# A change to a kernel

A Trainium2 kernel in raw Bass. Each change is traced through the code before it is run; then its result is given, and at the end why.

## The inputs

From the reference program:

~~~python
kernel_name = 'mk_cond_resid_d2_seqx_r4_2562d1'
~~~

The reference program's inputs, by name, type and shape:

~~~text
x: float32 [64, 64, 512]
cond_2048: float32 [64, 512]
L0_cond_W_ih: float32 [512, 1536]
L0_cond_W_hh: float32 [512, 1536]
L0_cond_b_ih: float32 [1536]
L0_cond_b_hh: float32 [1536]
L1_cond_ada_w: float32 [512, 3072]
L1_cond_ada_b: float32 [3072]
L1_cond_qkv_w: float32 [512, 6144]
L1_cond_qkv_b: float32 [6144]
L1_cond_out_w: float32 [2048, 512]
L1_cond_out_b: float32 [512]
L1_cond_ffn_w1: float32 [512, 2048]
L1_cond_ffn_b1: float32 [2048]
L1_cond_ffn_w2: float32 [2048, 512]
L1_cond_ffn_b2: float32 [512]
~~~

## The kernel

This version passes the check below. Parts that the changes do not touch are left out, as marked.

~~~python
from contextlib import ExitStack
import concourse.bass as bass
from concourse import mybir
ALU = mybir.AluOpType
ACT = mybir.ActivationFunctionType
AX = mybir.AxisListType
F32 = mybir.dt.float32
F32R = mybir.dt.float32r
def gru_then_transformer(nc, x, cond, w_ih, w_hh, b_ih, b_hh, ada_w, ada_b, qkv_w, qkv_b,
                         out_w, out_b, ffn_w1, ffn_b1, ffn_w2, ffn_b2, out):
    B, T, D = x.shape
    P = 128
    KC = D // P
    GT = 1024
    kept = ExitStack()
    with kept:
        adaT = kept.enter_context(nc.sbuf_tensor("adaT", [P, 4, KC, B], F32))
        ident = kept.enter_context(nc.sbuf_tensor("ident", [P, P], F32))
        columns = kept.enter_context(nc.sbuf_tensor("columns", [P, 88], F32))
        xT = [kept.enter_context(nc.sbuf_tensor(f"xnT_{h}", [P, KC, GT], F32R)) for h in ("hi", "lo")]
        shared = [kept.enter_context(nc.sbuf_tensor(f"shared_{h}", [P, 3 * KC * D], F32R)) for h in ("hi", "lo")]
        res_dram = nc.dram_tensor("res_dram", [B, T, D], F32, kind="Internal").ap()
        gate_dram = nc.dram_tensor("gate_dram", [2, B, D], F32, kind="Internal").ap()
        recurrence(nc, x, cond, w_ih, w_hh, b_ih, b_hh, ada_w, ada_b, qkv_w, qkv_b, ffn_b1, res_dram, gate_dram,
                   adaT, ident, columns, xT, shared)
        transformer(nc, qkv_w, qkv_b, out_w, out_b, ffn_w1, ffn_w2, ffn_b2, res_dram, gate_dram, adaT,
                    ident, columns, xT, shared, out)
def weights_shared(shared):
    parts = [t[:, n:n + 2048].rearrange("p (k n) -> p k n", k=4) for t in shared for n in (0, 2048, 4096)]
    return parts[0:2], parts[2:4], parts[4:6]
def recurrence(nc, x, cond, w_ih, w_hh, b_ih, b_hh, ada_w, ada_b, qkv_w, qkv_b, ffn_b1, res_dram, gate_dram,
               adaT, ident, columns, xT, shared):
    B, T, D = x.shape
    P = 128
    KC = D // P
    G3 = 3 * D
    HD = D // 2
    PAIRS = T // 2
    R, N, Z = range(3)
    COL = {R: 0, N: 2 * D, Z: D}
    ADA_SLOT = {0: 0, 1: 1, 3: 2, 4: 3}
    SEQS = 16
    SLOT = T // 8
    SLOTS = T // SLOT
    EPS = 1e-6
    def slot_at(s, offset):
        j = (s - offset) // SLOT
        return j if (s - offset) % SLOT == 0 and 0 <= j < SLOTS - 1 else None
    ctx = ExitStack()
    with ctx:
        def sb(name, shape, dt=F32):
            return ctx.enter_context(nc.sbuf_tensor(name, shape, dt))
        def ps(name):
            return ctx.enter_context(nc.psum_tensor(name, [P, 512], F32))
        def sem(name):
            return ctx.enter_context(nc.semaphore(name))
        wih_hi, wih_lo = (t[:].rearrange("p (k n) -> p k n", k=KC) for t in shared)
        wq, wk, _ = weights_shared(shared)
        whh = sb("whh", [P, KC, G3])
        raw = sb("raw", [P, 6 * KC * D])
# ... lines 61 to 115 left out
        def wait(eng, s, value):
            if value > 0:
                eng.wait_ge(s, value)
        def fold(c):
            return slice(c * B, (c + 1) * B), slice(c * HD, (c + 1) * HD)
        ps_hT = [t[:, 0:P].rearrange("p (c b) -> p c b", c=2) for t in (ps_hT0, ps_gate[Z])]
        hT_v = hT[:].rearrange("p (c i) m -> p i c m", c=2)
        condT_v = condT[:].rearrange("p (c i) b -> p i c b", c=2)
        def slot_columns(t, j):
            return t[:].rearrange("p k (b t) -> p k t b", t=T)[:, :, j * SLOT:(j + 1) * SLOT, :]
        def slot_rows(a):
            return a[:].rearrange("p (k t b) -> p k t b", k=KC, b=SEQS)
        def qk_chunk(n):
            cols = slice(n % 2 * 256, (n % 2 + 1) * 256)
            first = (0, qkv_w.shape[1] // 3)[n // 2] + n % 2 * 256
            return (qkv_w[:, first:first + 256].rearrange("(k p) n -> p k n", p=P),
                    *(w[:, :, cols] for w in (wq, wk)[n // 2]))
        block = ctx.enter_context(nc.Block())
        @block.sync
        def _(sp):
            def load_res(p, d):
                for c in range(2):
                    parts, cols = fold(c)
                    sp.dma_start(x_res[d][parts, :], x[:, 2 * p + d, cols]).then_inc(s_xres[d], 16)
            def load_pair(p):
                for e in range(2):
                    sp.dma_start(x_pair[p % 2][e * B:(e + 1) * B, :], x[:, 2 * p + e, :]).then_inc(s_xpair[p % 2], 16)
            def load_slot(j, steps):
                for d in range(2):
                    sp.wait_ge(s_store[d], 32 * (j * SLOT + steps) // 2)
                wait(sp, s_ln_xn, j)
                for i in range(steps):
                    sp.dma_start(ln_x[i * SEQS:(i + 1) * SEQS, :], res_dram[0:SEQS, j * SLOT + i, :]).then_inc(s_ln_in, 16)
# ... lines 149 to 155 left out
            for c in range(2 * KC):
# ... lines 157 to 162 left out
                sp.dma_start(to[:, k], w[k * P:(k + 1) * P, :]).then_inc(s[k], 16)
                for tile, b, g, half in biases[3 * (c - 3):3 * (c - 2)] if c >= 3 else []:
                    first = COL[g] + half * HD
                    sp.dma_start(tile[fold(half)[0], :], b[first:first + HD].partition_broadcast(B))\
                        .then_inc(s_bias_in, 16)
            for first, rows, b in ((0, 24, ada_b), (24, 48, qkv_b), (72, 16, ffn_b1)):
                sp.dma_start(bias_rows[first:first + rows, :], b.rearrange("(r p) -> r p", p=P)).then_inc(s_rows, 16)
            for d in range(2):
                load_res(0, d)
# ... lines 172 to 174 left out
            for s in range(T):
# ... lines 176 to 180 left out
                if p + 1 < PAIRS:
                    load_res(p + 1, d)
                if d == 0 and p + 2 < PAIRS:
                    sp.wait_ge(s_xtr, p + 1)
                    load_pair(p + 2)
# ... lines 186 to 209 left out
        def _(pool):
# ... lines 211 to 220 left out
            def scale_of(j):
                pool.wait_ge(s_ln_mv, j + 1)
                nc.gpsimd.tensor_tensor(veps[:], mv[:, 1:2], eps[:], ALU.add).then_inc(s_ln_veps, 1)
                nc.gpsimd.tensor_tensor(less_mean[:], mv[:, 0:1], minus[:], ALU.mult).then_inc(s_ln_mean, 1)
                pool.wait_ge(s_ln_veps, j + 1)
                wait(pool, s_ln_xn, j)
                nc.gpsimd.tensor_tensor(rstd[:], veps[:], mhalf[:], ALU.pow).then_inc(s_ln_rstd, 1)
                pool.wait_ge(s_ln_rstd, j + 1)
                pool.wait_ge(s_ln_mean, j + 1)
                nc.gpsimd.tensor_tensor(shift_by[:], less_mean[:], rstd[:], ALU.mult).then_inc(s_ln_shift, 1)
            def add_bias(g, s):
                p, d = s // 2, s % 2
                pool.wait_ge(s_gi_raw[g], p + 1)
                gi = gi_r[p % 2][d] if g == R else (gi_n if g == N else gi_z)[d]
                bias = {R: bias_r, N: bias_n, Z: bias_z}[g]
                nc.gpsimd.tensor_tensor(gi[:], gi[:], bias[:], ALU.add).then_inc(s_gi[g], 1)
            def add_res(s):
                p, d = s // 2, s % 2
                pool.wait_ge(s_h, s + 1)
                pool.wait_ge(s_xres[d], 32 * (p + 1))
                wait(pool, s_store[d], 32 * p)
                nc.gpsimd.tensor_tensor(xh[d][:], x_res[d][:], h[d][:], ALU.add).then_inc(s_xh, 1)
# ... lines 243 to 245 left out
            for s in range(T):
# ... lines 247 to 256 left out
                add_bias(Z, s)
                if s % 2 == 1 and s + 1 < T:
                    pool.wait_ge(s_gi[Z], s + 1)
                    add_bias(R, s + 1)
# ... lines 261 to 268 left out
        def _(act):
            def take_hT(n):
                act.wait_ge(s_htr, 2 * n + 1)
                nc.scalar.copy(hT_v[:, 0], ps_hT[0]).then_inc(s_hT[0], 1)
            def take_xT():
                nc.scalar.copy(xT_hi[:], ps_xT[:].rearrange("p (k b) -> p k b", k=KC)).then_inc(s_xT_hi, 1)
            def take_gi(g, p):
                act.wait_ge(s_gi_mm, 3 * p + g + 1)
                for d in range(2):
                    half = slice(d * B, (d + 1) * B)
                    gi = gi_r[p % 2][d] if g == R else (gi_n if g == N else gi_z)[d]
                    for c in range(2):
                        last = nc.scalar.copy(gi[fold(c)[0], :], ps_gi[g][half, fold(c)[1]])
                last.then_inc(s_gi_raw[g], 1)
            act.wait_ge(s_xtr, 1)
# ... lines 284 to 292 left out
            def take_slot(j):
                act.wait_ge(s_ln_aff, j + 1)
                nc.scalar.copy(slot_columns(xT[0], j), slot_rows(ln_t)).then_inc(s_ln_hi, 1)
            def scale_slot(j):
                act.wait_ge(s_ln_shift, j + 1)
                wait(act, s_ln_T, j)
                nc.scalar.activation(ln_xn[:], ln_x[:], ACT.Identity, bias=shift_by[:], scale=rstd[:]).then_inc(s_ln_xn, 1)
# ... lines 300 to 332 left out
        def _(dve):
            def take_hT(n):
                dve.wait_ge(s_htr, 2 * n + 2)
                nc.vector.tensor_copy(hT_v[:, 1], ps_hT[1]).then_inc(s_hT[1], 1)
            def take_xT_lo():
                nc.vector.tensor_tensor(xT_lo[:], ps_xT[:].rearrange("p (k b) -> p k b", k=KC),
                                        xT_hi[:].bitcast(F32), ALU.subtract).then_inc(s_xT_lo, 1)
            def take_ada(i):
                nc.vector.scalar_tensor_tensor(
                    out=adaT[:, ADA_SLOT[i]], in0=ps_ada[i][:, 0:KC * B].rearrange("p (k b) -> p k b", k=KC),
                    scalar=float(i in (1, 4)), in1=adab_col[:, i, :].unsqueeze(2).broadcast_to([P, KC, B]),
                    op0=ALU.add, op1=ALU.add).then_inc(s_ada, 1)
            def moments(j):
                dve.wait_ge(s_ln_in, 16 * (SLOT * (j + 1) + (2 if j == SLOTS - 1 else 0)))
                nc.vector.bn_stats(stat[:], ln_x[:]).then_inc(s_ln_moments, 1)
                dve.wait_ge(s_ln_moments, j + 1)
                dve.nop(nofuse=True)
                wait(dve, s_ln_shift, j)
                nc.vector.bn_aggr(mv[:], stat[:]).then_inc(s_ln_mv, 1)
            def ada_term(i):
                return adaT[:, i, :, 0:SEQS].unsqueeze(2).broadcast_to([P, KC, SLOT, SEQS])
            def slot_factor(j):
                dve.wait_ge(s_ln_T, j + 1)
                wait(dve, s_ln_lo, j)
                nc.vector.tensor_tensor(slot_rows(ln_t), slot_rows(ps_xT), ada_term(1), ALU.mult).then_inc(s_ln_scaled, 1)
            def slot_shift(j):
                dve.wait_ge(s_ln_scaled, j + 1)
                nc.vector.tensor_tensor(slot_rows(ln_t), slot_rows(ln_t), ada_term(0), ALU.add).then_inc(s_ln_aff, 1)
            def slot_low(j):
                dve.wait_ge(s_ln_hi, j + 1)
                nc.vector.tensor_tensor(slot_columns(xT[1], j), slot_rows(ln_t), slot_columns(xT[0], j).bitcast(F32),
                                        ALU.subtract).then_inc(s_ln_lo, 1)
            def lower_qk(n):
                _, hi, lo = qk_chunk(n)
                dve.wait_ge(s_qk_hi, n + 1)
                nc.vector.tensor_tensor(lo, raw_qk[n].rearrange("p (k n) -> p k n", k=KC), hi.bitcast(F32), ALU.subtract)\
                    .then_inc(s_qk_lo, 1)
# ... lines 370 to 379 left out
            for s in range(T):
# ... lines 381 to 386 left out
                if j is not None:
                    moments(j)
                if d == 0 and p + 1 < PAIRS:
                    dve.wait_ge(s_xT_hi, p + 2)
                    take_xT_lo()
# ... lines 392 to 444 left out
            slot_low(SLOTS - 1)
        @block.tensor
        def _(pe):
            def turn_h(d):
                for i, to in enumerate((ps_hT0, ps_gate[Z])):
                    nc.tensor.transpose(to[:, 0:P], h[d][:, i * P:(i + 1) * P], ident[:]).then_inc(s_htr, 1)
            def turn_x(p):
                pe.wait_ge(s_xpair[p % 2], 32 * (p // 2 + 1))
                for k in range(KC):
                    last = nc.tensor.transpose(ps_xT[:, k * P:(k + 1) * P], x_pair[p % 2][:, k * P:(k + 1) * P], ident[:])
                last.then_inc(s_xtr, 1)
            def project_x(g, ks):
                for k in ks:
                    for n, (a, w) in enumerate(((xT_hi, wih_hi), (xT_hi, wih_lo), (xT_lo, wih_hi))):
                        last = nc.tensor.matmul(ps_gi[g][:], a[:, k, :], w[:, k, COL[g]:COL[g] + D],
                                                start=(k == 0 and n == 0), stop=(k == KC - 1 and n == 2))
                if ks[-1] == KC - 1:
                    last.then_inc(s_gi_mm, 1)
            def project_slice(g, k):
                for c in range(2):
                    first = COL[g] + c * HD
                    last = nc.tensor.matmul(ps_gate[g][fold(c)[0], 0:HD], hT[:, k, :], whh[:, k, first:first + HD],
                                            start=(k == 0), stop=(k == KC - 1))
                return last
            def project_h(g, s):
                for k in (0, 2, 1, 3):
                    if g == R and k < 2:
                        pe.wait_ge(s_hT[k], s + 1)
                    if g == N and k == 0 and s == 2:
                        pe.wait_ge(s_cols, 1)
                    last = project_slice(g, k)
                last.then_inc(s_gate, 1)
            def first_gates():
                pe.wait_ge(s_hT[0], 1)
                pe.wait_ge(s_hT[1], 1)
                pe.wait_ge(s_condT, 2)
                for k in range(KC):
                    pe.wait_ge(s_whh[k], 16)
                    for g in (R, N, Z):
                        last = project_slice(g, k)
                        if k == KC - 1:
                            last.then_inc(s_gate, 1)
            def project_cond(i):
                pe.wait_ge(s_ada_raw[i], 16)
                for c in range(KC):
                    for k in range(KC):
                        for half in range(2):
                            at = c * P + half * B
                            last = nc.tensor.matmul(ps_ada[i][half * B:(half + 1) * B, c * B:(c + 1) * B],
                                                    ada_raw[:, i, k, at:at + B], condT[:, k, :],
                                                    start=(k == 0), stop=(k == KC - 1))
                last.then_inc(s_ada_mm, 1)
            def project_gates(ks):
                for k in ks:
                    for n, i in enumerate((2, 5)):
                        last = nc.tensor.matmul(ps_ada[i][n * B:(n + 1) * B, :], condT[:, k, :], ada_raw[:, i, k, :],
                                                start=(k == 0), stop=(k == KC - 1))
                if ks[-1] == KC - 1:
                    last.then_inc(s_ada_mm, 1)
            def turn_slot(j):
                pe.wait_ge(s_ln_xn, j + 1)
                for k in range(KC):
                    last = nc.tensor.transpose(ps_xT[:, k * P:(k + 1) * P], ln_xn[:, k * P:(k + 1) * P], ident[:])
                last.then_inc(s_ln_T, 1)
            pe.wait_ge(s_ident, 1)
# ... lines 510 to 519 left out
            for s in range(T):
                p, d = s // 2, s % 2
                last = p == PAIRS - 1
                if d == 0 and not last:
                    pe.wait_ge(s_xT_lo, p + 1)
                    if s in (8, 10):
# ... lines 526 to 535 left out
                if s == 1:
                    pe.wait_ge(s_hn, 2)
                    pe.wait_ge(s_rows, 48)
                    nc.tensor.transpose(ps_gate[N][:, 0:88], bias_rows[:], ident[0:88, 0:88]).then_inc(s_rowsT, 1)
                if s in (7, 9):
                    pe.wait_ge(s_xT_lo, p + 2)
# ... lines 542 to 561 left out
                if s + 1 < T:
                    pe.wait_ge(s_h, s + 1)
                    turn_h(d)
                if not last and d == 0:
                    pe.wait_ge(s_gi_raw[N], p + 1)
                    project_x(N, [0, 1])
# ... lines 568 to 573 left out
def transformer(nc, qkv_w, qkv_b, out_w, out_b, ffn_w1, ffn_w2, ffn_b2, res_dram, gate_dram, adaT,
                ident, columns, xT, shared, out):
    B, T, D = res_dram.shape
    P = 128
    KC = D // P
    H, DH = 16, 128
    HQ = 4
    QUADS = H // HQ
    GT = 1024
    HALF = GT // 2
    GROUPS = B * T // GT
    TILES = GT // P
    PAIRS = TILES // 2
    INNER = H * DH
    W = HQ * P
    SCALE = float(DH) ** -0.5
    EPS = 1e-6
    RAW = 3
    BANKS = 3
    FIN = 4
    LATE = TILES // 2
    VISITS = (0, 1, 2, 3, 2)
    HALVES = ((0, 0), (0, 1), (1, 0), (1, 1), (2, 0), (3, 0), (3, 1), (4, 1))
    BLOCKS = [(v, 2 * hf + mm) for v, hf in HALVES for mm in range(2)]
    QUARTERS = ((0, 0), (1, 0), (0, 1), (1, 1), (2, 0), (2, 1), (3, 0), (3, 1))
    rows = res_dram.rearrange("b t d -> (b t) d")
    out_rows = out.rearrange("b t d -> (b t) d")
    ORDER = ("gate", "norm", "scale", "shift", "lturn", "halve")
    def ln_slots(g, which, tiles):
        stages = [([[("gate", g, which, t)]] if which == 2 else []) +
                  [[("norm", g, which, t)], [("scale", g, which, t)],
                   [("lturn", g, which, t), ("shift", g, which, t)], [("halve", g, which, t)]] for t in tiles]
        slots = [[] for _ in range(len(tiles) + len(stages[0]) - 1)]
        for i, tile in enumerate(stages):
            for n, stage in enumerate(tile):
                slots[i + n] += stage
        return [sorted(x, key=lambda st: -ORDER.index(st[0])) for x in slots]
    def mix(units, *sides):
        sides = [list(s) for s in sides]
        for n, u in enumerate(units):
            yield u
            for s in sides:
                if s:
                    yield from s.pop(0)
        for s in sides:
            for slot in s:
                yield from slot
    def split(g, name, *parts):
        return [[("split", g, name, p)] for p in parts]
    def attention(g):
        prev = None
        for i, (v, hf) in enumerate(HALVES):
            new = i == 0 or HALVES[i - 1][0] != v
            for mm in range(2):
# ... lines 628 to 636 left out
                if prev:
                    yield ("lower", g, *prev)
                yield ("soft", g, v, m)
                side, late = [], []
                if new and mm == 0 and v and ahead:
                    side = [[]] + split(g, ("V", v), 0, 1)
                elif new and mm == 1:
                    side = split(g, ("O", v), 0, 1)
                if mm == 1 and i + 2 < len(HALVES) and HALVES[i + 2][0] != HALVES[i + 1][0]:
                    late = split(g, ("Q", HALVES[i + 2][0]), 0) + split(g, ("K", HALVES[i + 2][0]), 0)
                if mm == 0 and i + 1 < len(HALVES) and HALVES[i + 1][0] != v:
                    late = split(g, ("Q", HALVES[i + 1][0]), 1) + split(g, ("K", HALVES[i + 1][0]), 1)
                if i == 6 and mm == 1:
                    late = [[]] * 3 + split(g, ("V", 4), 0, 1)
                if i == 7:
# ... lines 652 to 657 left out
                else:
# ... lines 659 to 662 left out
                    yield from mix(outs, late)
                if new and i + 1 < len(HALVES) and mm == 1 and HALVES[i + 1][0] != v:
                    yield ("bv", g, HALVES[i + 1][0])
                elif not new and mm == 1 and i + 1 < len(HALVES):
                    yield ("bv", g, HALVES[i + 1][0])
                prev = (v, m)
        yield from [("gate", g, 2, 4), ("gate", g, 2, 5), ("pv", g, *prev), ("lower", g, *prev)]
    def ffn(g):
        last_group = g == GROUPS - 1
        def fp(f, hf):
            return [("Fp", g, f, hf, m) for m in range(HQ)]
        def fo(f, hf):
            return [("Fo", g, f, hf, i) for i in range(HQ)]
        def ln(t, *what):
            return [(w, g, 2, t) for w in what]
        def pairs(a, b):
            return [u for pair in zip(a, b) for u in pair]
# ... lines 680 to 699 left out
        yield from mix(pairs(fp(3, 1), fo(3, 0)), [x for slot in ln1[1:5] for x in (slot, [])], side)
# ... lines 701 to 707 left out
        side = split(g + 1, ("K", 0), 0) + split(g + 1, ("Q", 0), 1) + split(g + 1, ("K", 0), 1)
        yield from mix(fo(3, 1), ln1[5:], side)
        yield from first_projections(g + 1)
        for i in range(HQ):
            yield ("fin", g, LATE + i)
    def first_projections(g):
        yield from mix([("P", g, 0, j) for j in range(8)], ln_slots(g, 1, [4, 5, 6, 7]) if g else [],
                       [[]] * 3 + split(g, ("V", 0), 0) + [[]] + split(g, ("V", 0), 1))
        yield ("bv", g, 0)
    def all_steps():
        yield from first_projections(0)
        for g in range(GROUPS):
            yield from attention(g)
            yield from ffn(g)
    steps = list(all_steps())
    UNITS = ("P", "V", "O", "Fp", "Fo")
    place = {}
    taken = {"ACT": [], "DVE": []}
    def count_steps():
        seen = {}
        by_act = by_dve = 0
        for st in steps:
            kind = "unit" if st[0] in UNITS else st[0]
            place[st] = seen.get(kind, 0)
            seen[kind] = place[st] + 1
            if kind == "unit":
                by_act += st[0] in ("P", "Fp")
                by_dve += st[0] in ("V", "O", "Fo")
                taken["ACT"].append(by_act)
                taken["DVE"].append(by_dve)
    count_steps()
    unit_steps = [st for st in steps if st[0] in UNITS]
    ln_steps = [st for st in steps if st[0] == "norm"]
    ln2_place = {st: n for n, st in enumerate(st for st in ln_steps if st[2] == 2)}
    fp_place = {st: n for n, st in enumerate(st for st in unit_steps if st[0] == "Fp")}
    split_steps = [st for st in steps if st[0] == "split"]
    def ln_n(st):
        return place[("norm", *st[1:])]
    def ln2_n(g, t):
        return ln2_place[("norm", g, 2, t)]
    def half_visit(v, m):
        return HALVES.index((v, m // 2))
    def last_visit(t):
        return 3 if t < LATE else 4
    def last_tile(v):
        return LATE - 1 if v == 2 else TILES - 1
    def done(*unit):
        return place[unit] + 1
    ctx = ExitStack()
    with ctx:
        def sb(name, shape, dt=F32):
            return ctx.enter_context(nc.sbuf_tensor(name, shape, dt))
        def ps(name):
            return ctx.enter_context(nc.psum_tensor(name, [P, 512], F32))
        def sem(name):
            return ctx.enter_context(nc.semaphore(name))
        y = sb("y", [P, TILES, D])
        wq, wk, wv = weights_shared(shared)
        wo = [sb(f"wo_{h}", [P, KC, W], F32R) for h in ("hi", "lo")]
        raw = [sb(f"raw{i}", [P, 2 * W]) for i in range(RAW)]
        qT = [sb(f"qT{i}", [P, HQ, HALF]) for i in range(2)]
        kT = [sb(f"kT{i}", [P, HQ, HALF]) for i in range(2)]
        at = [sb(f"at_{h}", [P, 4, W], F32R) for h in ("hi", "lo")]
        v_sb = [sb(f"v{i}", [P, W]) for i in range(2)]
        soft = sb("soft", [P, 512])
        pT = sb("pT", [P, 512])
        row_max, row_sum, row_rec = (sb(n, [P, 8]) for n in ("row_max", "row_sum", "row_rec"))
        xr = [sb(f"xr{i}", [P, D]) for i in range(2)]
        gt = [sb(f"gt{i}", [P, D]) for i in range(2)]
        xn = [sb(f"xn{i}", [P, D]) for i in range(2)]
        tmp = sb("tmp", [P, D])
        stat, mv = sb("stat", [P, 6]), [sb(f"mv{i}", [P, 2]) for i in range(2)]
        eps, mhalf, minus, veps, less_mean = (sb(n, [P, 1]) for n in ("eps", "mhalf", "minus", "veps", "less_mean"))
        rstd, shift_by = ([sb(f"{n}{i}", [P, 1]) for i in range(2)] for n in ("rstd", "shift_by"))
        qkvb, f1b = columns[:, 24:24 + 3 * H], columns[:, 24 + 3 * H:24 + 4 * H]
        bv, ob, b2 = (sb(n, [P, D])[:] for n in ("bv", "ob", "b2"))
        F1_IN, F2_IN = (wq, wo, wv, wq), (wv, wq, wo, wv)
        ps_u = [ps(f"ps_u{i}") for i in range(BANKS)]
        ps_s, ps_pt, ps_ln = ps("ps_s"), ps("ps_pt"), ps("ps_ln")
        ps_pv = [ps(f"ps_pv{i}") for i in range(2)]
        s_unit, s_act_took, s_dve_took = sem("s_unit"), sem("s_act_took"), sem("s_dve_took")
        s_raw = [sem(f"s_raw{i}") for i in range(RAW)]
        s_w_hi, s_w_lo = sem("s_w_hi"), sem("s_w_lo")
        s_score, s_turned, s_head = sem("s_score"), sem("s_turned"), sem("s_head")
        s_max, s_less, s_exp, s_sum, s_rec, s_prob = (sem(f"s_{n}") for n in ("max", "less", "exp", "sum", "rec", "prob"))
        s_pT, s_at_hi, s_at_lo = sem("s_pT"), sem("s_at_hi"), sem("s_at_lo")
        s_hid_lo = sem("s_hid_lo")
        s_xr, s_gt = [sem(f"s_xr{i}") for i in range(2)], [sem(f"s_gt{i}") for i in range(2)]
        s_moments, s_mv, s_veps, s_less_mean, s_rstd, s_shift_by, s_xn = (
            sem(f"s_{n}") for n in ("moments", "mv", "veps", "less_mean", "rstd", "shift_by", "xn"))
        s_lnT, s_scaled, s_aff, s_xhi, s_xlo = (sem(f"s_{n}") for n in ("lnT", "scaled", "aff", "xhi", "xlo"))
        s_added, s_gated, s_x2, s_twice = sem("s_added"), sem("s_gated"), sem("s_x2"), sem("s_twice")
        s_kept = [sem(f"s_kept{i}") for i in range(2)]
        s_sum_here, s_gate_here = [sem(f"s_sum_here{i}") for i in range(FIN)], [sem(f"s_gate_here{i}") for i in range(FIN)]
        s_end_gated, s_end, s_stored = sem("s_end_gated"), sem("s_end"), sem("s_stored")
        s_const, s_bv, s_fill = sem("s_const"), sem("s_bv"), sem("s_fill")
        def wait(eng, s, value):
            if value > 0:
                eng.wait_ge(s, value)
        def wait_bank(eng, st):
            n = place[st] - BANKS
            if n < 0:
                return
            if unit_steps[n][0] in ("P", "Fp"):
                eng.wait_ge(s_act_took, taken["ACT"][n])
            else:
                eng.wait_ge(s_dve_took, taken["DVE"][n])
        def bank(st):
            return ps_u[place[st] % BANKS]
        def chunk(name, part):
            what, i = name
            cols = slice(part * 2 * P, (part + 1) * 2 * P)
            ks = slice(part * 2, part * 2 + 2)
            if what in ("Q", "K", "F1"):
                if what != "F1":
                    i = VISITS[i]
                w, at_col = {"Q": (qkv_w, i * W), "K": (qkv_w, INNER + i * W), "F1": (ffn_w1, i * W)}[what]
                src = w[:, at_col + part * 2 * P:at_col + (part + 1) * 2 * P].rearrange("(k p) n -> p k n", p=P)
                dst = F1_IN[i] if what == "F1" else wk if what == "K" else wq
                return src, [d[:, :, cols] for d in dst], KC
            if what == "V":
                w = qkv_w[:, 2 * INNER + VISITS[i] * W:2 * INNER + (VISITS[i] + 1) * W]
            elif what == "O":
                w = out_w[VISITS[i] * W:(VISITS[i] + 1) * W, :]
            else:
                w = ffn_w2[i * W:(i + 1) * W, :]
            dst = F2_IN[i] if what == "F2" else wv if what == "V" else wo
            return w.rearrange("(k p) n -> p k n", p=P)[:, ks, :], [d[:, ks, :] for d in dst], 2
        def region_read(g, name, part):
            what, i = name
            if what in ("Q", "K"):
                if i > 0:
                    return done("P", g, HALVES.index((i - 1, last_tile(i - 1) // LATE)), 4 * part + 3)
                if g == 0:
                    return 0
                return done("Fp", g - 1, 3, 1, 2 * part + 1) if what == "Q" else done("Fo", g - 1, 3, 0, HQ - 1)
            if what == "V":
                if i > 0:
                    return done("V", g, i - 1, last_tile(i - 1))
                return done("Fo", g - 1, 3, 1, HQ - 1) if g else 0
            if what == "O":
                if i > 0:
                    return done("O", g, i - 1, last_tile(i - 1))
                return done("Fo", g - 1, 2, 1, HQ - 1) if g else 0
            if what == "F1":
                return (done("P", g, len(HALVES) - 1, 4 * part + 3), done("O", g, len(VISITS) - 1, TILES - 1),
                        done("Fo", g, 0, 1, HQ - 1), done("Fo", g, 1, 1, HQ - 1))[i]
            return (done("V", g, len(VISITS) - 1, TILES - 1), done("Fp", g, 0, 1, HQ - 1),
                    done("Fp", g, 1, 1, HQ - 1), done("Fp", g, 2, 1, HQ - 1))[i]
        def chunk_ready(g, name, part):
            return place[("split", g, name, part)] + 1
        def ln_columns(t):
            return slice(t * P, (t + 1) * P)
        def hid(f, hf):
            return (wk, at)[QUARTERS.index((f, hf)) % 2]
        def score_cols(i, c, s):
            return ((i * 2 + c) * 2 + s) * T
        block = ctx.enter_context(nc.Block())
        @block.sync
        def _(sp):
            def load_chunk(n):
                _, g, name, part = split_steps[n]
                src, _, k = chunk(name, part)
                wait(sp, s_w_lo, n - RAW + 1)
                sp.dma_start(raw[n % RAW][:].rearrange("p (k n) -> p k n", k=k), src).then_inc(s_raw[n % RAW], 16)
            def load_gate(dst, which, g, t, s):
                for i in range(2):
                    row = gate_dram[which, 2 * (g * TILES + t) + i, :]
                    sp.dma_start(dst[i * T:(i + 1) * T, :], row.partition_broadcast(T)).then_inc(s, 16)
            def load_ln(n):
                _, g, which, t = ln_steps[n]
                b = n % 2
                if n >= 2:
# ... lines 881 to 883 left out
                    else:
                        sp.wait_ge(s_kept[b], 16 * kept_before(n))
                sp.dma_start(xr[b][:], rows[(g * TILES + t) * P:(g * TILES + t + 1) * P, :]).then_inc(s_xr[b], 16)
                if which == 2:
                    n2 = ln2_n(g, t)
                    wait(sp, s_gated, n2 - 1)
                    load_gate(gt[n2 % 2][:], 0, g, t, s_gt[n2 % 2])
            def kept_before(n):
                return sum(1 for m in range(n % 2, n, 2) if ln_steps[m][2] == 2)
            def load_fin(g, t):
                n = g * TILES + t
                for st in range(2):
                    sp.wait_ge(s_kept[st], 16 * ((g + 1) * LATE))
                sp.dma_start(qT[1][:, t % FIN, :], rows[n * P:(n + 1) * P, :]).then_inc(s_sum_here[t % FIN], 16)
                load_gate(kT[1][:, t % FIN, :], 1, g, t, s_gate_here[t % FIN])
            load_ln(0)
# ... lines 900 to 904 left out
            for st in steps:
                what, g = st[0], st[1]
                if what == "split" and place[st] + RAW < len(split_steps):
                    load_chunk(place[st] + RAW)
                elif what == "bv":
                    v = st[2]
                    q = VISITS[v]
                    if g or v:
                        before = ("V", g, v - 1, last_tile(v - 1)) if v else ("V", g - 1, len(VISITS) - 1, TILES - 1)
                        sp.wait_ge(s_dve_took, taken["DVE"][place[before]])
                    sp.dma_start(bv, qkv_b[2 * INNER + q * W:2 * INNER + (q + 1) * W].partition_broadcast(P))\
                        .then_inc(s_bv, 16)
                elif what == "scale":
                    n = ln_n(st)
                    if st[2] == 2:
                        t = st[3]
                        sp.wait_ge(s_twice, ln2_n(g, t) + 1)
                        sp.dma_start(rows[(g * TILES + t) * P:(g * TILES + t + 1) * P, :], xr[n % 2][:])\
                            .then_inc(s_kept[n % 2], 16)
                    if n + 2 < len(ln_steps):
# ... lines 925 to 984 left out
        def _(act):
            for st in steps:
                what, g = st[0], st[1]
                if what == "split":
# ... lines 989 to 991 left out
                    act.wait_ge(s_raw[n % RAW], 16 * (n // RAW + 1))
                    wait(act, s_unit, region_read(g, name, part))
                    nc.scalar.copy(dst[0], raw[n % RAW][:].rearrange("p (k n) -> p k n", k=k)).then_inc(s_w_hi, 1)
                elif what == "P":
                    _, _, i, j = st
                    q, w, hd = VISITS[HALVES[i][0]], j // 2 % 2, 2 * (j // 4) + j % 2
                    act.wait_ge(s_unit, place[st] + 1)
                    if j == 0:
                        if i >= 2:
                            act.wait_ge(s_score, place[("score", g, *BLOCKS[2 * i - 3])] + 1)
                        elif g and i == 0:
                            act.wait_ge(s_score, place[("score", g - 1, *BLOCKS[-3])] + 1)
                        elif g:
                            act.wait_ge(s_end, g * TILES)
                    nc.scalar.activation((qT, kT)[w][i % 2][:, hd, :], bank(st)[:], ACT.Identity,
                                         bias=qkvb[:, w * H + q * HQ + hd:w * H + q * HQ + hd + 1]).then_inc(s_act_took, 1)
                elif what == "Fp":
                    _, _, f, hf, m = st
                    n = fp_place[st]
                    order = QUARTERS.index((f, hf))
                    act.wait_ge(s_unit, place[st] + 1)
                    wait(act, s_hid_lo, n - 1)
                    if m == 0:
                        if order < 2:
                            act.wait_ge(s_head, place[("pv", g, *BLOCKS[-1])] + 1)
                            act.wait_ge(s_unit, (done("P", g, len(HALVES) - 1, 7),
                                                 done("O", g, len(VISITS) - 1, TILES - 1))[order])
                        else:
                            act.wait_ge(s_unit, done("Fo", g, *QUARTERS[order - 2], HQ - 1))
                    bias = f1b[:, f * HQ + m:f * HQ + m + 1]
                    nc.scalar.activation(v_sb[n % 2][:], bank(st)[:], ACT.Gelu, bias=bias)
                    nc.scalar.activation(hid(f, hf)[0][:, m, :], bank(st)[:], ACT.Gelu, bias=bias).then_inc(s_act_took, 1)
                elif what == "soft":
                    n = place[st]
                    act.wait_ge(s_less, n + 1)
                    nc.scalar.activation(soft[:], soft[:], ACT.Exp, scale=SCALE).then_inc(s_exp, 1)
                elif what == "turn":
# ... lines 1029 to 1031 left out
                    nc.scalar.copy(pT[:], ps_pt[:]).then_inc(s_pT, 1)
                elif what == "lower":
                    _, _, q, m = st
                    n = place[st]
                    act.wait_ge(s_head, n + 1)
                    b = BLOCKS.index((q, m))
                    if b >= 2:
                        act.wait_ge(s_unit, done("O", g, BLOCKS[b - 2][0], 2 * BLOCKS[b - 2][1] + 1))
                    elif g:
                        act.wait_ge(s_unit, done("Fo", g - 1, 3, 1, HQ - 1))
                    for s in range(2):
                        to = at[0][:, 2 * (m % 2):2 * (m % 2) + 2, :].rearrange("p i (h s t) -> p (i h) s t", s=2, t=T)
# ... lines 1044 to 1052 left out
                elif what == "halve":
# ... lines 1054 to 1057 left out
                    if which == 2:
                        act.wait_ge(s_unit, max(done("V", g, v, t), done("P", g, HALVES.index((v, hf)), 7)))
                    elif g:
                        act.wait_ge(s_unit, done("Fp", g - 1, 3, hf, HQ - 1))
                    nc.scalar.copy(xT[0][:, :, ln_columns(t)], tmp[:].rearrange("p (k t) -> p k t", k=KC)).then_inc(s_xhi, 1)
        @block.vector
        def _(dve):
            for st in steps:
# ... lines 1066 to 1073 left out
                elif what == "V":
                    _, _, q, t = st
                    dve.wait_ge(s_unit, place[st] + 1)
                    if t % 2 == 0:
                        wait(dve, s_head, place[("score", g, q, t // 2)])
                    if place[st] == min(place[("V", g, q, i)] for i in (0, LATE) if ("V", g, q, i) in place):
                        dve.wait_ge(s_bv, 16 * (len(VISITS) * g + q + 1))
                    nc.vector.tensor_tensor(v_sb[t % 2][:], bank(st)[:], bv, ALU.add).then_inc(s_dve_took, 1)
                elif what == "score":
                    n = place[st]
# ... lines 1084 to 1090 left out
                elif what == "soft":
# ... lines 1092 to 1096 left out
                    nc.vector.reciprocal(row_rec[:], row_sum[:]).then_inc(s_rec, 1)
                    dve.wait_ge(s_rec, n + 1)
                    nc.vector.tensor_tensor(probs, probs, row_rec[:].unsqueeze(2).broadcast_to([P, 8, T]), ALU.mult)\
                        .then_inc(s_prob, 1)
                elif what == "lower":
                    _, _, q, m = st
                    n = place[st]
                    hi, lo = (a[:, 2 * (m % 2):2 * (m % 2) + 2, :].rearrange("p i (h s t) -> p (i h) s t", s=2, t=T) for a in at)
                    for s in range(2):
                        dve.wait_ge(s_at_hi, 2 * n + s + 1)
                        nc.vector.tensor_tensor(lo[:, :, s, :], ps_pv[s][:].rearrange("p (x t) -> p x t", t=T),
                                                hi[:, :, s, :].bitcast(F32), ALU.subtract).then_inc(s_at_lo, 1)
                elif what in ("O", "Fo"):
                    if what == "O":
                        _, _, q, t = st
                        first, bias = q == 0, ob
                    else:
                        _, _, f, hf, i = st
                        t = LATE * hf + i
                        first, bias = f == 0, b2
                    dve.wait_ge(s_unit, place[st] + 1)
                    if what == "O" and first:
                        if g == 0 and t == 0:
                            dve.wait_ge(s_const, 32)
                        elif g and t == 0:
                            dve.wait_ge(s_stored, 16 * TILES * g)
                    if what == "Fo" and first:
                        dve.wait_ge(s_twice, ln2_n(g, t) + 1)
                        dve.wait_ge(s_xn, place[("norm", g, 2, t)] + 1)
                    done_y = nc.vector.tensor_tensor(y[:, t, :], bank(st)[:], bias if first else y[:, t, :], ALU.add)
                    done_y.then_inc(s_dve_took, 1)
                elif what == "Fp":
                    _, _, f, hf, m = st
                    n = fp_place[st]
                    dve.wait_ge(s_act_took, taken["ACT"][place[st]])
                    nc.vector.tensor_tensor(hid(f, hf)[1][:, m, :], v_sb[n % 2][:], hid(f, hf)[0][:, m, :].bitcast(F32),
                                            ALU.subtract).then_inc(s_hid_lo, 1)
                elif what == "norm":
                    _, _, which, t = st
                    n = place[st]
                    if which == 1:
                        dve.wait_ge(s_xr[n % 2], 16 * (n // 2 + 1))
                        src = xr[n % 2][:]
                    else:
                        src = y[:, t, :]
                        dve.wait_ge(s_x2, ln2_n(g, t) + 1)
                    wait(dve, s_mv, n)
                    nc.vector.bn_stats(stat[:], src).then_inc(s_moments, 1)
                    dve.wait_ge(s_moments, n + 1)
                    dve.nop(nofuse=True)
                    wait(dve, s_shift_by, n - 1)
                    nc.vector.bn_aggr(mv[n % 2][:], stat[:]).then_inc(s_mv, 1)
                elif what == "shift":
                    _, _, which, t = st
                    n = ln_n(st)
                    two = 2 * (which - 1)
                    at_b = slice(2 * (g * TILES + t), 2 * (g * TILES + t) + 2)
                    dve.wait_ge(s_lnT, n + 1)
                    wait(dve, s_xlo, n)
                    t4, p4 = (a[:].rearrange("p (k b t) -> p k b t", k=KC, b=2) for a in (tmp, ps_ln))
                    factor, term = (adaT[:, two + i, :, at_b].unsqueeze(3).broadcast_to([P, KC, 2, T]) for i in (1, 0))
                    nc.vector.tensor_tensor(t4, p4, factor, ALU.mult).then_inc(s_scaled, 1)
                    dve.wait_ge(s_scaled, n + 1)
                    nc.vector.tensor_tensor(t4, t4, term, ALU.add).then_inc(s_aff, 1)
                elif what == "halve":
                    t = st[3]
                    n = ln_n(st)
                    dve.wait_ge(s_xhi, n + 1)
                    nc.vector.tensor_tensor(xT[1][:, :, ln_columns(t)], tmp[:].rearrange("p (k t) -> p k t", k=KC),
                                            xT[0][:, :, ln_columns(t)].bitcast(F32), ALU.subtract).then_inc(s_xlo, 1)
        @block.tensor
        def _(pe):
            def product(st, a, w, ready=None):
                for k in range(KC):
                    if ready:
                        ready(k)
                    for i, (ha, hw) in enumerate(((0, 0), (0, 1), (1, 0))):
                        last = nc.tensor.matmul(bank(st)[:], a(ha, k), w(hw, k), start=(k == 0 and i == 0),
                                                stop=(k == KC - 1 and i == 2))
                last.then_inc(s_unit, 1)
            for st in steps:
                what, g = st[0], st[1]
                if what in UNITS:
                    wait_bank(pe, st)
                if what == "P":
                    _, _, i, j = st
                    (v, hf), w, hd = HALVES[i], j // 2 % 2, 2 * (j // 4) + j % 2
                    cols = slice(hf * HALF, (hf + 1) * HALF)
                    if hd % 2 == 0 and (g or v):
                        pe.wait_ge(s_w_lo, chunk_ready(g, ("QK"[w], v), hd // 2))
                    if g and i < 2 and j == 0:
                        pe.wait_ge(s_xlo, place[("norm", g, 1, LATE * hf + LATE - 1)] + 1)
                    weights = (wq, wk)[w]
                    product(st, lambda h, k: weights[h][:, k, hd * P:(hd + 1) * P], lambda h, k: xT[h][:, k, cols])
                elif what == "Fp":
                    _, _, f, hf, m = st
                    cols = slice(hf * HALF, (hf + 1) * HALF)
                    if hf == 0 and m % 2 == 0:
                        pe.wait_ge(s_w_lo, chunk_ready(g, ("F1", f), m // 2))
                    if f == 0 and m == 0:
                        pe.wait_ge(s_xlo, place[("norm", g, 2, LATE * hf + LATE - 1)] + 1)
                    w1 = F1_IN[f]
                    product(st, lambda h, k: w1[h][:, k, m * P:(m + 1) * P], lambda h, k: xT[h][:, k, cols])
                elif what == "V":
                    _, _, q, t = st
                    if t % LATE == 0:
                        pe.wait_ge(s_w_lo, chunk_ready(g, ("V", q), 1))
                    product(st, lambda h, k: xT[h][:, k, t * P:(t + 1) * P], lambda h, k: wv[h][:, k, :])
                elif what == "O":
                    _, _, q, t = st
                    if t % LATE == 0:
                        pe.wait_ge(s_w_lo, chunk_ready(g, ("O", q), 1))
                    if t % 2 == 0:
                        pe.wait_ge(s_at_lo, 2 * place[("lower", g, q, t // 2)] + 2)
                    product(st, lambda h, k: at[h][:, t % 4, k * P:(k + 1) * P], lambda h, k: wo[h][:, k, :])
                elif what == "Fo":
                    _, _, f, hf, i = st
                    if hf == 0 and i == 0:
                        pe.wait_ge(s_w_lo, chunk_ready(g, ("F2", f), 1))
                    w2, hidden = F2_IN[f], hid(f, hf)
                    def hidden_ready(k):
                        pe.wait_ge(s_hid_lo, fp_place[("Fp", g, f, hf, k)] + 1)
                    product(st, lambda h, k: hidden[h][:, k, i * P:(i + 1) * P], lambda h, k: w2[h][:, k, :],
                            hidden_ready if i == 0 else None)
                elif what == "score":
                    _, _, q, m = st
                    n = place[st]
                    i_half = half_visit(q, m)
                    q_half, k_half = qT[i_half % 2], kT[i_half % 2]
                    pe.wait_ge(s_act_took, taken["ACT"][place[("P", g, i_half, 7)]])
                    wait(pe, s_less, n)
                    for i in range(2):
                        for c in range(2):
                            for s in range(2):
                                tok = ((m % 2) * 2 + i) * P + s * T
                                col = score_cols(i, c, s)
                                for e in range(2):
                                    last = nc.tensor.matmul(ps_s[e * T:(e + 1) * T, col:col + T],
                                                            q_half[:, 2 * c + e, tok:tok + T],
                                                            k_half[:, 2 * c + e, tok:tok + T], start=True, stop=True)
                    last.then_inc(s_score, 1)
                elif what == "turn":
                    n = place[st]
                    pe.wait_ge(s_prob, n + 1)
                    wait(pe, s_pT, n)
                    for x in range(4):
                        last = nc.tensor.transpose(ps_pt[:, x * P:(x + 1) * P], soft[:, x * P:(x + 1) * P], ident[:])
                    last.then_inc(s_turned, 1)
                elif what == "pv":
                    _, _, q, m = st
                    n = place[st]
                    pe.wait_ge(s_pT, n + 1)
                    pe.wait_ge(s_dve_took, taken["DVE"][place[("V", g, q, 2 * m + 1)]])
                    wait(pe, s_at_lo, 2 * n)
                    for i in range(2):
                        for hd in range(HQ):
                            c, e = hd // 2, hd % 2
                            x = (i * 2 + c) * P + e * T
                            to = slice((i * HQ + hd) * T, (i * HQ + hd + 1) * T)
                            for half in range(2):
                                d = hd * P + half * T
                                for s in range(2):
                                    keys = slice(s * T, (s + 1) * T)
                                    last = nc.tensor.matmul(ps_pv[s][half * T:(half + 1) * T, to],
                                                            v_sb[i][keys, d:d + T], pT[keys, x:x + T],
                                                            start=True, stop=True)
                    last.then_inc(s_head, 1)
                elif what == "lturn":
# ... lines 1265 to 1267 left out
                    for k in range(KC):
                        last = nc.tensor.transpose(ps_ln[:, k * P:(k + 1) * P], xn[n % 2][:, k * P:(k + 1) * P], ident[:])
                    last.then_inc(s_lnT, 1)
_INS = ['x', 'cond_2048', 'L0_cond_W_ih', 'L0_cond_W_hh', 'L0_cond_b_ih', 'L0_cond_b_hh', 'L1_cond_ada_w',
        'L1_cond_ada_b', 'L1_cond_qkv_w', 'L1_cond_qkv_b', 'L1_cond_out_w', 'L1_cond_out_b', 'L1_cond_ffn_w1',
        'L1_cond_ffn_b1', 'L1_cond_ffn_w2', 'L1_cond_ffn_b2']
_OUTS = [((64, 64, 512), 'float32')]
def kernel(**inputs):
# ... lines 1276 to 1281 left out
    for name in _INS:
        a = _np.ascontiguousarray(inputs[name])
        arrays[f"in_{name}_dram"] = a
        args.append(nc.dram_tensor(f"in_{name}_dram", a.shape, _mybir.dt.from_np(a.dtype), kind="ExternalInput").ap())
    for i, (shape, dtype) in enumerate(_OUTS):
        dt = _mybir.dt.from_np(_np.dtype(dtype))
        args.append(nc.dram_tensor(f"out_{i}_dram", shape, dt, kind="ExternalOutput").ap())
# ... lines 1289 to 1292 left out
~~~

## The check

Each version is built for the chip and then run in the instruction-level simulator with its race detector on. The run must end, and the outputs must be finite and agree with the reference within bounds. A version can fail by a data race, a semaphore race, a deadlock, NaN or inf, wrong values, a read of memory that it has not written, or a refusal by the build. The simulator fills memory that was never written with NaN and refuses most reads of bytes that still belong to an earlier tile. The race detector takes semaphore waits and drains, with what follows from them, as order. Queue order serves between TensorE's matmuls and transposes, except in the row-tile case below; on another engine it does not order a compute instruction's write after an earlier compute instruction's read, whatever the distance. It also counts as data races, when nothing orders them, two engines on one PSUM bank and 32-partition quadrant, reads included; two matmuls from different row tiles of one tiling mode into one bank and quadrant; and two Pool instructions in which different Q7 cores both read or both write the same 16 partitions, the cores being counted from each operand's start partition. A wait on an engine's compute instruction covers its earlier compute instructions. Most reads of SBUF or PSUM bytes last written under another tensor's name are refused, padding included.

## Change 1, to the kernel above

~~~diff
--- before.py
+++ after.py
@@ -1174,8 +1174,28 @@
                         last = nc.tensor.matmul(bank(st)[:], a(ha, k), w(hw, k), start=(k == 0 and i == 0),
                                                 stop=(k == KC - 1 and i == 2))
                 last.then_inc(s_unit, 1)
+            def half_product(j, n, half):
+                w, hd = j // 2 % 2, 2 * (j // 4) + j % 2
+                k, i = n // 3, n % 3
+                rows, (ha, hw) = slice(half * T, (half + 1) * T), ((0, 0), (0, 1), (1, 0))[i]
+                return nc.tensor.matmul(bank(("P", 0, 0, j))[:], (wq, wk)[w][ha][rows, k, hd * P:(hd + 1) * P],
+                                        xT[hw][rows, k, 0:HALF], start=(n == 0 and half == 0),
+                                        stop=(n == 11 and half == 1))
+            for j in range(10):
+                if j < 8:
+                    wait_bank(pe, ("P", 0, 0, j))
+                for n in range(12):
+                    if j < 8:
+                        half_product(j, n, 0)
+                    before = 12 * (j - 1) + n - 1
+                    if 0 <= before < 96:
+                        last = half_product(before // 12, before % 12, 1)
+                        if before % 12 == 11:
+                            last.then_inc(s_unit, 1)
             for st in steps:
                 what, g = st[0], st[1]
+                if what == "P" and g == 0 and st[2] == 0:
+                    continue
                 if what in UNITS:
                     wait_bank(pe, st)
                 if what == "P":
~~~

### Trace

1. The diff, in order.
 - `half_product(j, n, half)` is new. It issues one matmul for unit ("P",0,0,j), with contraction rows `half*64..half*64+63` of wq/wk and xT, into `bank(("P", 0, 0, j))`.
 - `for j in range(10)` is new. It interleaves half 0 of unit j with half 1 lagging by 13 matmuls, calls `wait_bank` for j < 8, and increments s_unit after term 11 of half 1.
 - A `continue` skips the eight P steps with g = 0, i = 0 in PE's step loop. ACT, DVE and SP loops are unchanged.

2. Is the unit numbering intact? `first_projections(0)` yields P j = 0..7 as the first units, so place = j and the banks are ps_u0, 1, 2, 0, 1, 2, 0, 1. The `mix` side steps there are splits and empty slots (`ln_slots` is `[]` for g = 0), then "bv". PE has no work for any of them. Hoisting the products ahead of the loop therefore leaps over no PE instruction.

3. What waits did the skipped steps carry? `if hd % 2 == 0 and (g or v)` is false for g = v = 0, and `if g and i < 2` is false. Only `wait_bank` remains, and it is reissued for each j. Weights and xT come from the recurrence under the same shared names, so no wait is lost.

4. Loop by hand, `before = 12*(j-1)+n-1`.
 - j = 0: before runs -13..-2, so only half 0 of unit 0, terms 0..11, into bank 0.
 - j = 1: n = 0 gives -1, with half 0 (1,0) into bank 1. n = 1 gives 0, so half 0 (1,1) into bank 1, then half 1 (0,0) into bank 0. n = 11 gives 10.
 - j = 2: n = 0 gives 11: half 0 (2,0) into bank 2, then half 1 (0,11) into bank 0, and s_unit reaches 1. n = 1 gives half 1 (1,0) into bank 1.
 - j = 5: n = 0 gives 47, half 1 of (3,11), s_unit = 4. n = 1 gives 48, half 1 of (4,0).
 - j = 8: n = 0 gives 83, (6,11), s_unit = 7. n = 11 gives 94.
 - j = 9: n = 0 gives 95, (7,11), s_unit = 8. Later n exceed 95.
 Each unit thus gets 12 + 12 matmuls and one increment; the count of eight agrees with what ACT expects.

5. Can this deadlock? In block j = 3, `wait_bank` waits for ACT's copy of unit 0. ACT needs s_unit 1, raised in block 2 at n = 0, before that wait. In block 7 the wait is for unit 4, whose increment came in block 6 at n = 0. No cycle arises. ACT's other waits for these first P steps are its s_unit counts; the splits of g = 0, v = 0 have `region_read` of 0. The omitted ACT split lines are unchanged.

6. Does the accumulation come out right? `start` is set only at n = 0, half 0. Per the Trainium skill's PSUM page, that clears the bits of the whole bank on the written quadrants, and later matmuls add where bits are set. Output is all 128 partitions x 512 fp32, exactly one bank. Half 1 has no start and adds. Between the start of unit j and its last half 1 at block j+2, n = 0, does anything else start in its bank? Unit j+3 shares it but begins in block j+3. The sum over both halves and (hi,hi), (hi,lo), (lo,hi) matches the original apart from order.

7. Operand legality: both operands start at partition 0 or 64 with 64 rows, F32R on both, moving width 512. Stationary is 64 x 128. The bounds `hd*P` reach 512 at hd = 3. Nothing reads outside the tensors, and no new memory is allocated.

8. Now the row tiles. Contraction rows 0..63 use row tile 0 and rows 64..127 row tile 64, both in 64-row tiling. Adjacent matmuls do go to different banks: in block j, half 0 is on bank j%3 and half 1 on (j-1)%3, or (j-2)%3 at n = 0. Does the stagger suffice at the handover of one bank? For bank 0, the last row-tile-0 write is (0,11) at the end of block 0, and the first row-tile-64 write is (0,0) in block 1, n = 1. Between them stand only half 0 (1,0) and half 0 (1,1), both in tile 0. No semaphore wait stands between: `wait_bank` for j = 1 returns at `if n < 0`.

9. Do later waits cover it? At block j+1 the wait is for ACT's take of unit j-2, whose s_unit increment sits on half 1 (j-2,11), issued at block j-1, n = 0. That covers PE work only up to block j-1, n = 0. Half 0 of unit j, all in block j, is later, and its writes meet half 1 of unit j in block j+1. So every one of the eight units has tile-0 writes and tile-64 writes to one bank and all four quadrants with no wait between.

10. Does queue order help? The check grants queue order between TensorE's matmuls and transposes, except between matmuls from different row tiles of one tiling mode into one bank and quadrant. The Trainium skill's PSUM page says two TensorE writes from different row tiles of one tiling mode into one bank and quadrant raise a collision, and that software must synchronise them. Its TensorE page reports matmuls ending in program order, which might make the spaced pair harmless in time; the stated rule, however, is about order, not distance. The existing "pv" step writes `ps_pv[s]` with row half s, so each row tile keeps its own bank; the new code departs from that.

11. Does reuse across units close? Unit 3's half 0 starts in bank 0 after the wait on ACT's take of unit 0, which covers half 1 (0,11). That pair is ordered. ACT reads against PE writes are likewise ordered by s_unit and s_act_took.

12. Weighing: counts, values, waits on banks and operands all hold. The remaining fault is the unsynchronised handover from row tile 0 to row tile 64 within each of banks 0, 1 and 2, first met at unit 0, and present on every schedule. The forecast is a data race; the main doubt is whether the spacing of the two tiles' writes is accepted as order.

Verdict before the run: it fails with a data race (chance of passing: 17 in 100).

### Result

The version failed with a data race.

~~~text
PsumBankConflict: PSUM bank conflict (core 0): PE WRITE(ps_u0) and the earlier PE WRITE(ps_u0) both use PSUM bank 0, partitions 0-31, and nothing orders them: the earlier instruction is PE instruction #3125 and engine PE is only synchronized with PE instructions through #3113. PSUM collision: two Tensor Engine matmuls from different row tiles (stationary operands at SBUF partitions 0 and 64, tiling mode 64x128) write the same PSUM bank quadrant (partitions 0-127 and 0-127) without ordering. The PE array runs different row tiles of one tiling mode concurrently; on trn2 this is NRT error 1004 (PSUM_COLLISION) at 4 or more fp32 columns per matmul and silently wrong sums at 1-2 columns.
Prior Instruction I-16159 :  PE Matmult out=[dt.float32@ps_u0_set:[[512, 128], [1, 512]]] in=[dt.float32r@xnT_hi_set+3072:[[4096, 64], [1, 512]], dt.float32r@shared_hi_set+3584:[[6144, 64], [1, 128]]] start_tensor_calc=False stop_tensor_calc=False tile_size=(64, 128) tile_position=(0, 0) 
Current Instruction I-16162 :  PE Matmult out=[dt.float32@ps_u0_set:[[512, 128], [1, 512]]] in=[dt.float32r@xnT_hi_set+262144:[[4096, 64], [1, 512]], dt.float32r@shared_hi_set+393216:[[6144, 64], [1, 128]]] start_tensor_calc=False stop_tensor_calc=False tile_size=(64, 128) tile_position=(64, 0) 
~~~

## Trying a fix

Step 8 found it. PE #3125 (I-16159: xnT_hi+3072, shared_hi+3584) is half 0 of unit 0, term 11; I-16162 (+262144, +393216) is half 1, term 0, both on ps_u0. Synchronization stops at #3113. Every unit's handover needs a completion wait.

~~~diff
--- before.py
+++ after.py
@@ -802,4 +802,5 @@
         s_end_gated, s_end, s_stored = sem("s_end_gated"), sem("s_end"), sem("s_stored")
         s_const, s_bv, s_fill = sem("s_const"), sem("s_bv"), sem("s_fill")
+        s_half0 = sem("s_half0")
         def wait(eng, s, value):
             if value > 0:
@@ -1187,7 +1188,11 @@
                 for n in range(12):
                     if j < 8:
-                        half_product(j, n, 0)
+                        first = half_product(j, n, 0)
+                        if n == 11:
+                            first.then_inc(s_half0, 1)
                     before = 12 * (j - 1) + n - 1
                     if 0 <= before < 96:
+                        if before % 12 == 0:
+                            pe.wait_ge(s_half0, before // 12 + 1)
                         last = half_product(before // 12, before % 12, 1)
                         if before % 12 == 11:
~~~

Term 11 of half 0 raises s_half0 before half 1 of that unit waits for it, so all twelve earlier writes are covered in each of eight units. The next increment follows the wait, so counts cannot race or block. Interleaving stays, with the two halves on different banks, and reuse is closed by wait_bank. The remaining risk is the added semaphore. Chance of passing: 91 in 100.

The patched version passed the check.

The run confirms that waiting on `s_half0` orders each unit's handover; the patched version was not run on a chip. It cures the fault and keeps the split and the interleaving. For units 0 to 6 PE also holds back the next unit's half 0 after its terms 0 and 1, until term 11 is complete; after unit 7 there is no next half 0. A wait for j at the top of blocks 1 to 8 would also serve.

## Why change 1 failed

Writes from different row tiles of one tiling mode into one PSUM bank and quadrant need synchronisation, by the check and the PSUM page; queue order does not serve. Before the change, each of these products contracted all 128 rows, so no row tiles met.

Whether a chip would be harmed is unclear: matmuls measured start and end in program order, and two 512-column matmuls of tile 0 (for unit 7, of tile 64) lie between, so real overlap looks unlikely.

The trace in hindsight. The trace's forecast was right, and step 8 decided it.

Step 9 misplaces an increment: "issued at block j-1, n = 0". The last half 1 matmul of unit j-2 is issued in block j, n = 0, as step 4's own unit 0 in block 2 shows. "Half 0 of unit j, all in block j, is later" is therefore also false: term 0 precedes that increment and, for units 2 to 6, is covered; terms 1 to 11 are not. "No wait between" fails for units 2 to 6, where `wait_bank` stands between but does not reach term 11. For units 0, 1 and 7 the wait that step 9 places at block j+1 does not exist.

Step 8's "Adjacent matmuls do go to different banks" fails in block 0, where all twelve use bank 0, for the first two of block 1, both on bank 1, for half 1 (6,10) and (6,11) at the end of block 7 and the start of block 8, both on bank 0, and from block 8, n = 1 on, where only half 1 of unit 7 is left and all twelve use bank 1.

The result settles step 12's doubt: spacing is not accepted as order. The patched version keeps that spacing and adds a completion wait.

To carry over. When matmuls from different row tiles of one tiling mode write one PSUM bank and quadrant, look for a semaphore wait or a drain at the handover that covers the last matmul of the other row tile; interleaved matmuls and queue order do not count.
